# Routing block: slot-placement one-hots built five node blocks at a time, with the matching matmul and semaphore counts

A Trainium2 kernel in raw Bass, reviewed for correctness before it was run.

## The reference

~~~python
import numpy as np
import jax
import jax.numpy as jnp
def _softmax(x, axis=-1):
    return jax.nn.softmax(x, axis=axis)
def _gelu(x):
    return jax.nn.gelu(x, approximate=True)
def _silu(x):
    return jax.nn.silu(x)
def _sigmoid(x):
    return jax.nn.sigmoid(x)
def _layernorm(x, axis=-1, eps=1e-05):
    m = jnp.mean(x, axis=axis, keepdims=True)
    v = jnp.var(x, axis=axis, keepdims=True)
    return (x - m) / jnp.sqrt(v + eps)
def _scatter_add(tgt, idx, src, axis=0):
    return tgt.at[idx].add(src)
def _segment_sum(src, seg, n):
    return jax.ops.segment_sum(src, seg, n)
kernel_name = 'mk_gnn_ffn_d1_gnn_r16_c94e8f'
def setup_inputs(seed: int=0):
    np.random.seed(seed)
    _w = jnp.asarray
    def _rec_inputs():
        import jax
        import jax.numpy as jnp
        _gk = jax.random.key(seed)
        x = -0.000364 + 1 * jax.random.normal(jax.random.fold_in(_gk, 1), (3125, 768), jnp.float32)
        src = jax.random.randint(jax.random.fold_in(_gk, 2), (50000,), 0, 3125, jnp.int32)
        dst = jax.random.randint(jax.random.fold_in(_gk, 3), (50000,), 0, 3125, jnp.int32)
        _o = jnp.argsort(dst, stable=True)
        src = src[_o]
        dst = dst[_o]
        return (x, src, dst)
    x, src, dst = _rec_inputs()
    def _L0_gnn_setup():
        import jax, jax.numpy as jnp
        import numpy as np
        N = 1250
        E_RAND = 20000
        NEG_SLOPE = 0.2
        def gat_layer(x, W, a_src, a_dst, bias, src, dst, heads, out_c, concat):
            n = x.shape[0]
            h = (x @ W).reshape(n, heads, out_c)
            al_s = jnp.einsum('nhc,hc->nh', h, a_src)
            al_d = jnp.einsum('nhc,hc->nh', h, a_dst)
            e = jax.nn.leaky_relu(al_s[src] + al_d[dst], NEG_SLOPE)
            m = jax.ops.segment_max(e, dst, num_segments=n)
            ex = jnp.exp(e - m[dst])
            z = jax.ops.segment_sum(ex, dst, num_segments=n)
            alpha = ex / (z[dst] + 1e-16)
            msg = h[src] * alpha[:, :, None]
            out = jax.ops.segment_sum(msg, dst, num_segments=n)
            out = out.reshape(n, heads * out_c) if concat else out.mean(axis=1)
            return out + bias
        key = jax.random.key(seed)
        ks = jax.random.split(key, 10)
        x = jax.random.normal(ks[0], (N, 768), dtype=jnp.float32)
        src = jax.random.randint(ks[1], (E_RAND,), 0, N)
        dst = jax.random.randint(ks[2], (E_RAND,), 0, N)
        loop = jnp.arange(N)
        edge_index = jnp.stack([jnp.concatenate([src, loop]), jnp.concatenate([dst, loop])])
        s = 1.0 / np.sqrt(768.0)
        W1 = jax.random.normal(ks[3], (768, 768), dtype=jnp.float32) * s
        a_src1 = jax.random.normal(ks[4], (8, 96), dtype=jnp.float32) * 0.1
        a_dst1 = jax.random.normal(ks[5], (8, 96), dtype=jnp.float32) * 0.1
        b1 = jnp.zeros((768,), dtype=jnp.float32)
        W2 = jax.random.normal(ks[6], (768, 768), dtype=jnp.float32) * s
        a_src2 = jax.random.normal(ks[7], (1, 768), dtype=jnp.float32) * 0.1
        a_dst2 = jax.random.normal(ks[8], (1, 768), dtype=jnp.float32) * 0.1
        b2 = jnp.zeros((768,), dtype=jnp.float32)
        return {'x': x, 'edge_index': edge_index, 'W1': W1, 'a_src1': a_src1, 'a_dst1': a_dst1, 'b1': b1, 'W2': W2, 'a_src2': a_src2, 'a_dst2': a_dst2, 'b2': b2}
    _L0_gnn_all = _L0_gnn_setup()
    _L0_gnn_in = {k: v for k, v in _L0_gnn_all.items() if k in ('W1', 'a_src1', 'a_dst1', 'b1', 'W2', 'a_src2', 'a_dst2', 'b2')}
    del _L0_gnn_all
    def _L0_ffn_setup():
        import jax, jax.numpy as jnp
        import numpy as np
        B, T, C, H, E, TOPK, DR = (2, 128, 768, 192, 8, 2, 24)
        def _normalize(v, axis=-1, eps=1e-12):
            return v / jnp.maximum(jnp.linalg.norm(v, axis=axis, keepdims=True), eps)
        key = jax.random.key(seed)
        ks = jax.random.split(key, 16)
        std = 0.02
        n = lambda k, shape, s=std: (s * jax.random.normal(k, shape)).astype(jnp.float32)
        emb = jax.random.normal(ks[3], (E, DR), dtype=jnp.float32)
        emb = emb / (jnp.linalg.norm(emb, axis=-1, keepdims=True) + 1e-08)
        return {'x': jax.random.normal(ks[0], (B, T, C), dtype=jnp.float32), 'router_w': n(ks[1], (E, C)), 'probe_w': n(ks[2], (DR, C)), 'router_emb': emb, 'fatigue': jnp.zeros((E,), jnp.float32), 'energy': jnp.ones((E,), jnp.float32), 'w_fast1': n(ks[4], (E, C, H)), 'w_slow1': n(ks[5], (E, C, H)), 'h_fast1': n(ks[6], (E, C, H), 0.005), 'm_gate1': jax.random.uniform(ks[7], (E,), dtype=jnp.float32), 'b1': jnp.zeros((E, H), jnp.float32), 'w_fast2': n(ks[8], (E, H, C)), 'w_slow2': n(ks[9], (E, H, C)), 'h_fast2': n(ks[10], (E, H, C), 0.005), 'm_gate2': jax.random.uniform(ks[11], (E,), dtype=jnp.float32), 'b2': jnp.zeros((E, C), jnp.float32)}
    _L0_ffn_all = _L0_ffn_setup()
    _L0_ffn_in = {k: v for k, v in _L0_ffn_all.items() if k in ('router_w', 'probe_w', 'router_emb', 'fatigue', 'energy', 'w_fast1', 'w_slow1', 'h_fast1', 'm_gate1', 'b1', 'w_fast2', 'w_slow2', 'h_fast2', 'm_gate2', 'b2')}
    del _L0_ffn_all
    return {'x': x, 'src': src, 'dst': dst, 'L0_gnn_W1': _L0_gnn_in['W1'], 'L0_gnn_a_src1': _L0_gnn_in['a_src1'], 'L0_gnn_a_dst1': _L0_gnn_in['a_dst1'], 'L0_gnn_b1': _L0_gnn_in['b1'], 'L0_gnn_W2': _L0_gnn_in['W2'], 'L0_gnn_a_src2': _L0_gnn_in['a_src2'], 'L0_gnn_a_dst2': _L0_gnn_in['a_dst2'], 'L0_gnn_b2': _L0_gnn_in['b2'], 'L0_ffn_router_w': _L0_ffn_in['router_w'], 'L0_ffn_probe_w': _L0_ffn_in['probe_w'], 'L0_ffn_router_emb': _L0_ffn_in['router_emb'], 'L0_ffn_fatigue': _L0_ffn_in['fatigue'], 'L0_ffn_energy': _L0_ffn_in['energy'], 'L0_ffn_w_fast1': _L0_ffn_in['w_fast1'], 'L0_ffn_w_slow1': _L0_ffn_in['w_slow1'], 'L0_ffn_h_fast1': _L0_ffn_in['h_fast1'], 'L0_ffn_m_gate1': _L0_ffn_in['m_gate1'], 'L0_ffn_b1': _L0_ffn_in['b1'], 'L0_ffn_w_fast2': _L0_ffn_in['w_fast2'], 'L0_ffn_w_slow2': _L0_ffn_in['w_slow2'], 'L0_ffn_h_fast2': _L0_ffn_in['h_fast2'], 'L0_ffn_m_gate2': _L0_ffn_in['m_gate2'], 'L0_ffn_b2': _L0_ffn_in['b2']}
def reference(x, src, dst, L0_gnn_W1, L0_gnn_a_src1, L0_gnn_a_dst1, L0_gnn_b1, L0_gnn_W2, L0_gnn_a_src2, L0_gnn_a_dst2, L0_gnn_b2, L0_ffn_router_w, L0_ffn_probe_w, L0_ffn_router_emb, L0_ffn_fatigue, L0_ffn_energy, L0_ffn_w_fast1, L0_ffn_w_slow1, L0_ffn_h_fast1, L0_ffn_m_gate1, L0_ffn_b1, L0_ffn_w_fast2, L0_ffn_w_slow2, L0_ffn_h_fast2, L0_ffn_m_gate2, L0_ffn_b2):
    import jax
    import jax.numpy as jnp
    def _L0_gnn_ref(x, edge_index, W1, a_src1, a_dst1, b1, W2, a_src2, a_dst2, b2):
        import jax, jax.numpy as jnp
        import numpy as np
        N = 1250
        E_RAND = 20000
        NEG_SLOPE = 0.2
        def gat_layer(x, W, a_src, a_dst, bias, src, dst, heads, out_c, concat):
            n = x.shape[0]
            h = (x @ W).reshape(n, heads, out_c)
            al_s = jnp.einsum('nhc,hc->nh', h, a_src)
            al_d = jnp.einsum('nhc,hc->nh', h, a_dst)
            e = jax.nn.leaky_relu(al_s[src] + al_d[dst], NEG_SLOPE)
            m = jax.ops.segment_max(e, dst, num_segments=n)
            ex = jnp.exp(e - m[dst])
            z = jax.ops.segment_sum(ex, dst, num_segments=n)
            alpha = ex / (z[dst] + 1e-16)
            msg = h[src] * alpha[:, :, None]
            out = jax.ops.segment_sum(msg, dst, num_segments=n)
            out = out.reshape(n, heads * out_c) if concat else out.mean(axis=1)
            return out + bias
        src, dst = (edge_index[0], edge_index[1])
        h = gat_layer(x, W1, a_src1, a_dst1, b1, src, dst, heads=8, out_c=96, concat=True)
        h = jax.nn.elu(h)
        out = gat_layer(h, W2, a_src2, a_dst2, b2, src, dst, heads=1, out_c=768, concat=False)
        return out
    def _L0_ffn_ref(x, router_w, probe_w, router_emb, fatigue, energy, w_fast1, w_slow1, h_fast1, m_gate1, b1, w_fast2, w_slow2, h_fast2, m_gate2, b2):
        import jax, jax.numpy as jnp
        import numpy as np
        B, T, C, H, E, TOPK, DR = (2, 128, 768, 192, 8, 2, 24)
        def _normalize(v, axis=-1, eps=1e-12):
            return v / jnp.maximum(jnp.linalg.norm(v, axis=axis, keepdims=True), eps)
        Bd, Td, Cd = x.shape
        logits = jnp.einsum('btc,ec->bte', x, router_w)
        tok_proxy = x.mean(axis=-1, keepdims=True)
        router_gain = jnp.linalg.norm(router_emb, axis=-1)
        base_bias = 0.02 * tok_proxy
        gain_bias = 0.02 * tok_proxy * router_gain
        tok_unit = _normalize(jnp.einsum('btc,dc->btd', x, probe_w))
        align_bias = 0.02 * jnp.einsum('btd,ed->bte', tok_unit, _normalize(router_emb))
        logits = logits + base_bias + gain_bias + align_bias + 0.1 * energy - 0.1 * fatigue
        g, idx = jax.lax.top_k(logits, TOPK)
        gates = jax.nn.softmax(g, axis=-1)
        N = Bd * Td
        gates_full = jnp.zeros((N, E), x.dtype).at[jnp.arange(N)[:, None], idx.reshape(N, TOPK)].set(gates.reshape(N, TOPK))
        flat_x = x.reshape(N, Cd)
        def body(acc, p):
            wf1, ws1, hf1, mg1, bb1, wf2, ws2, hf2, mg2, bb2, ge = p
            W1 = wf1 + mg1 * ws1 + hf1
            h = jnp.square(jnp.maximum(flat_x @ W1 + bb1, 0.0))
            W2 = wf2 + mg2 * ws2 + hf2
            y = h @ W2 + bb2
            return (acc + ge[:, None] * y, None)
        out, _ = jax.lax.scan(body, jnp.zeros((N, Cd), x.dtype), (w_fast1, w_slow1, h_fast1, m_gate1, b1, w_fast2, w_slow2, h_fast2, m_gate2, b2, gates_full.T))
        return out.reshape(Bd, Td, Cd)
    edge_index = jnp.stack([src, dst])
    x = x + _L0_gnn_ref(_layernorm(x, axis=-1), edge_index, L0_gnn_W1, L0_gnn_a_src1, L0_gnn_a_dst1, L0_gnn_b1, L0_gnn_W2, L0_gnn_a_src2, L0_gnn_a_dst2, L0_gnn_b2)
    x = x + _L0_ffn_ref(_layernorm(x, axis=-1)[None], L0_ffn_router_w, L0_ffn_probe_w, L0_ffn_router_emb, L0_ffn_fatigue, L0_ffn_energy, L0_ffn_w_fast1, L0_ffn_w_slow1, L0_ffn_h_fast1, L0_ffn_m_gate1, L0_ffn_b1, L0_ffn_w_fast2, L0_ffn_w_slow2, L0_ffn_h_fast2, L0_ffn_m_gate2, L0_ffn_b2)[0]
    return x
_drawn_inputs = setup_inputs
def setup_inputs(seed=0):
    import zlib
    import numpy as np
    out = dict(_drawn_inputs(seed))
    spreads = {'L0_gnn_b1': (0.0, 0.1),
     'L0_gnn_b2': (0.0, 0.1),
     'L0_ffn_fatigue': (0.0, 0.49),
     'L0_ffn_energy': (1.0, 0.555),
     'L0_ffn_b1': (0.0, 0.382),
     'L0_ffn_b2': (0.0, 0.1)}
    factors = {'L0_gnn_a_dst2': 2.677, 'L0_ffn_probe_w': 6.951, 'L0_ffn_router_emb': 7.343}
    for name, (base, spread) in spreads.items():
        noise = np.random.default_rng([zlib.crc32(name.encode()), seed]).standard_normal(out[name].shape)
        drawn = base * np.exp(spread * noise) if base else spread * noise
        out[name] = jnp.asarray(drawn.astype(out[name].dtype))
    for name, factor in factors.items():
        out[name] = (out[name] * factor).astype(out[name].dtype)
    return out
~~~

## The kernel before

This version passed the check below.

Parts that the change does not touch are left out, as marked.

~~~python
import concourse.bass as bass
from concourse import mybir
from contextlib import ExitStack
P = 128
N, C, E = 3125, 768, 50000
NB = -(-N // P)
NP = NB * P
KC = C // P
NT = 392
EP = NT * P
RING = 14
UN = 14
BATCH = 7
AHEAD = 4
WIN = 64
WIN_BITS = 6
GUESS = 0x5f3759df
NW = NP // WIN
WPB = P // WIN
TURNS = NT // UN
PICKS = 6
LOOKS = 3
PER = PICKS // LOOKS
GATHERS = UN - PICKS
GT = 8
GROUPS = NT // GT
GPB = 4
LOOK_BLOCKS = GROUPS // GPB
FB = LOOK_BLOCKS + 4
GF = 4
FIRST_GROUPS = (LOOK_BLOCKS + 2) * GPB
LOOKED = FIRST_GROUPS * GF
PACE = 8
SCORES_FROM = 5
QUOTA = 3
ROW_GROUPS = ((0, 4), (4, 4), (8, 4), (12, 4), (16, 4), (20, 2), (22, 2), (24, 1))
LO = 2 * GPB
# ... lines 38 to 40 left out
US = 7
SCAN_AT = 8
STORES_BEFORE1 = 10
EARLY = 8
OPEN_AT1 = 15
HEADS = (8, 1)
ROW = 776
HALF = ROW // 2
HC = ROW // 8
CHUNK = C // 2
ZC = 8
NE, HID, DR = 8, 192, 24
EH = NE * HID
W1_UNITS = EH * KC // C
UNITS = W1_UNITS + 2 * NE
LATE = UNITS - EARLY
SB = 5
XB = 4
RB = 7
PLACES = 4
TOP = 2
HB = HID - P
TILES = (TOP * NP + NE * (P - 1)) // P
TU = 3
RW = NE + DR + NE + 1
NEG = -1e30
SLOPE = 0.2
LN_EPS = 1e-5
f32, i32, u32, u16, bf16 = mybir.dt.float32, mybir.dt.int32, mybir.dt.uint32, mybir.dt.uint16, mybir.dt.bfloat16
ALU = mybir.AluOpType
ACT = mybir.ActivationFunctionType
AX = mybir.AxisListType.X
# ... lines 73 to 88 left out
def gnn_ffn(nc, io, out):
    with ExitStack() as ctx:
        def sb(name, shape, dt=f32):
            return ctx.enter_context(nc.sbuf_tensor(name, shape, dt))
        part_sems, parts_run = [], [0]
        ids = sorted(nc.free_semaphores)
        def sem(name):
            half = len(ids) // 2
            assert len(part_sems) < half
            part_sems.append(nc.alloc_semaphore(name=name, num=ids[parts_run[0] % 2 * half + len(part_sems)]))
# ... lines 99 to 104 left out
        def dram(name, shape):
            return nc.dram_tensor(name, shape, f32).ap()
        score_tab = dram("score_tab", (NP, HEADS[0]))
        lo_rows = nc.dram_tensor("lo_rows", (EP,), bf16).ap()
# ... lines 109 to 173 left out
        acc = ctx.enter_context(nc.psum_tensor("acc", [P, 4, 512], f32))
        tps = ctx.enter_context(nc.psum_tensor("tps", [P, 2, 512], f32))
        mps = ctx.enter_context(nc.psum_tensor("mps", [P, 2, 512], f32))
# ... lines 177 to 216 left out
        def attention_weights(st, l, k, j, w, vec, prod):
            H = HEADS[l]
# ... lines 219 to 225 left out
        KEPT = at[0]
# ... lines 227 to 245 left out
        def features():
            H = HEADS[0]
            L = "_f0"
# ... lines 249 to 265 left out
            LP = NT // 4
# ... lines 267 to 292 left out
            with nc.Block() as block:
# ... lines 294 to 329 left out
                def _(pool):
# ... lines 331 to 341 left out
                    for b in range(NB):
                        pool.indirect_dma_start(near[:, b, :].bitcast(i32), None, io["dst_rows"],
                                                bass.IndirectOffsetOnAxis(ap=tile_i[:, b:b + 1], axis=0)).then_inc(near_in[b // SB], 16)
                    pool.wait_ge(open_set, 1)
                    pool.indirect_dma_start(open_rows.bitcast(i32)[0:NW, :], None, io["dst_rows"],
                                            bass.IndirectOffsetOnAxis(ap=open_tile[0:NW, 0:1], axis=0)).then_inc(open_in, 16)
                @block.vector
                def _(dve):
                    st = Steps(dve, chain_v)
                    V = nc.vector
# ... lines 352 to 406 left out
                    def compared(g):
                        dve.wait_ge(near_in[g], 16 * SB)
                        for j in range(SB):
                            b = g * SB + j
# ... lines 411 to 561 left out
        def features_next():
            H = HEADS[0]
            L = "_f1"
# ... lines 565 to 582 left out
            with nc.Block() as block:
# ... lines 584 to 614 left out
                def _(dve):
                    st = Steps(dve, chain_v)
                    V = nc.vector
# ... lines 618 to 706 left out
        def products_scores_first():
            H = HEADS[0]
            L = "_p"
# ... lines 710 to 721 left out
            EW = NT * 8
# ... lines 723 to 727 left out
            W = H * NB
# ... lines 729 to 733 left out
            R = NT // 4
# ... lines 735 to 737 left out
            with nc.Block() as block:
# ... lines 739 to 781 left out
                def _(pe):
# ... lines 783 to 824 left out
                    steps = {(LOOK_BLOCKS, 5): lambda: carry_out(0, dst_s[:, NT - 1, :]),
                             (LOOK_BLOCKS + 1, 1): lambda: carry_back(0, 2),
                             (FB + 1, 0): lambda: carry_out(1, peak[:, NT - 1, :]),
                             (FB + 1, 1): lambda: carry_back(1, 0),
                             (FB + 3, 1): lambda: carry_out(2, top[:, 0, :]),
                             (FB + 3, 2): lambda: carry_back(2, 1),
                             (NB - 1, 0): lambda: weights_out(0),
                             (NB - 1, 1): lambda: weights_out(1),
                             (NB - 1, 2): lambda: weights_out(2),
                             (NB - 1, 3): lambda: weights_out(3),
                             (NB - 1, 4): lambda: weights_out(4),
                             (NB - 1, 5): lambda: weights_out(5)}
                    def before_chunk(b):
                        return lambda k: steps[b, k]() if (b, k) in steps else None
                    for b in range(LOOK_BLOCKS, NB):
                        products(b, b % 2, late_lookups(b) if LOOK_BLOCKS + 2 <= b < FB else before_chunk(b))
# ... lines 841 to 881 left out
                def _(dve):
                    st = Steps(dve, chain_v)
                    V = nc.vector
# ... lines 885 to 896 left out
                    def picks(G, j, g, n):
                        dve.wait_ge(lo_in[g], n * 16 + 16)
                        dve.sem_inc(tick_v, 1)
                        V.tensor_scalar(pick[j], lo_b[g], pcol, None, ALU.is_equal).then_inc(pick_ready, 1)
                    def masked(G, j):
                        st.step(V.tensor_tensor(mask, iota_f[:, 0:NB].unsqueeze(1).to_broadcast([P, GF, NB]),
                                                hi_s[:, ds(G * GF, GF)].unsqueeze(2).to_broadcast([P, GF, NB]), ALU.is_equal))
                        dve.wait_ge(look_ps, G + 1)
                        dve.sem_inc(tick_v, 1)
                        for a in range(2):
                            ins = V.tensor_tensor(prod[:, a * 2 * W:(a + 1) * 2 * W].rearrange("p (t h n) -> p t h n", t=2, h=H),
                                                  look[j][:, a, 0:2 * W].rearrange("p (t h n) -> p t h n", t=2, h=H),
                                                  mask[:, a * 2:(a + 1) * 2, :].unsqueeze(2).to_broadcast([P, 2, H, NB]), ALU.mult)
                        st.step(ins)
                        dve.sem_inc(look_used, 1)
# ... lines 912 to 962 left out
        def products_scores():
            L = "_q"
# ... lines 965 to 996 left out
            R = NT // 4
            rows = spot_r(4 * P).rearrange("p (c n) -> p c n", c=4)
            look = (tps, mps)
            with nc.Block() as block:
# ... lines 1001 to 1024 left out
                def _(sp):
# ... lines 1026 to 1042 left out
                    for G in range(GROUPS - LO1):
                        sp.wait_ge(pick_ready, G + 1)
                        sp.dma_start(lo_b[G % LO1], lo_rows[(G + LO1) * (GT * P):(G + LO1 + 1) * (GT * P)].partition_broadcast(P)
                                     ).then_inc(lo_in[G % LO1], 16)
                        if G % 2 == 1 and loaded < US:
                            load(loaded)
                            loaded += 1
                        if G == SCAN_AT:
                            sp.wait_ge(first_st, 16 * NB)
                            sp.dma_start(first_s, first_val[1].rearrange("(p t) h -> p (t h)", p=P)).then_inc(first_in, 16)
                        if G >= SCAN_AT and (G - SCAN_AT) * LATE >= (stored + 1) * GPB1 * NB:
                            store(stored)
                            stored += 1
# ... lines 1056 to 1073 left out
                def _(pe):
# ... lines 1075 to 1093 left out
                    with pe.Fori(0, LOOK_BLOCKS1 // 2) as i:
                        for j in range(2):
                            products(i * 2 + j, j, lambda k: lookup(i * LO1 + (j * GPB1 + turn_of[k]), (j * GPB1 + turn_of[k]) % 2) if k in turn_of else None)
                    lookup(GROUPS - 1, 0)
                    def carry_out(n, col):
# ... lines 1099 to 1109 left out
                    def openings_out():
                        pe.wait_ge(open_in, 16)
                        nc.tensor.transpose(tps[:, 1, 0:NW], open_rows[0:NW, :], ident[0:NW, 0:NW]).then_inc(open_ps, 1)
                    steps = {(LOOK_BLOCKS1, 0): lambda: carry_out(0, dst_s[:, NT - 1:NT]),
                             (LOOK_BLOCKS1, 1): lambda: carry_back(0, 2),
                             (LOOK_BLOCKS1, 4): lambda: carry_out(1, peak_s[:, NT - 1:NT]),
                             (LOOK_BLOCKS1, 5): lambda: carry_back(1, 0),
                             (LOOK_BLOCKS1 + 1, 2): lambda: carry_out(2, top[:, 0:1]),
                             (LOOK_BLOCKS1 + 1, 3): lambda: carry_back(2, 1),
                             (LOOK_BLOCKS1 + 5, 0): weights_out,
                             (LOOK_BLOCKS1 + 6, 3): openings_out}
                    def before_chunk(b):
                        return lambda k: steps[b, k]() if (b, k) in steps else None
                    for b in range(LOOK_BLOCKS1, LOOK_BLOCKS1 + 7):
                        products(b, b % 2, before_chunk(b))
                    first = LOOK_BLOCKS1 + 7
                    assert first % 2 == 1 and (NB - first) % 2 == 0
                    with pe.Fori(0, (NB - first) // 2) as i:
                        for j in range(2):
                            products(i * 2 + (first + j), (first + j) % 2, lambda k: None)
                @block.scalar
                def _(act):
# ... lines 1132 to 1156 left out
                    for b in range(NB):
                        if b + 1 < NB:
                            slot(b + 1, (b + 1) % 2)
                        while j < LATE and j * NB < (b + 1) * LATE:
                            scale(j)
                            j += 1
# ... lines 1163 to 1176 left out
                def _(dve):
                    st = Steps(dve, chain_v)
                    V = nc.vector
# ... lines 1180 to 1190 left out
                    def picks(G, j, g, n):
                        dve.wait_ge(lo_in[g], n * 16 + 16)
                        dve.sem_inc(tick_v, 1)
                        V.tensor_scalar(pick[j], lo_b[g], pcol, None, ALU.is_equal).then_inc(pick_ready, 1)
                    def masked(G, j):
                        st.step(V.tensor_tensor(mask, iota_f[:, 0:NB].unsqueeze(1).to_broadcast([P, GT, NB]),
                                                hi_s[:, ds(G * GT, GT)].unsqueeze(2).to_broadcast([P, GT, NB]), ALU.is_equal))
                        dve.wait_ge(look_ps, G + 1)
                        dve.sem_inc(tick_v, 1)
                        for a in range(2):
                            ins = V.tensor_tensor(prod[:, a * 12 * NB:(a + 1) * 12 * NB].rearrange("p (t c n) -> p t c n", t=4, c=3),
                                                  look[j][:, a, 0:12 * NB].rearrange("p (t c n) -> p t c n", t=4, c=3),
                                                  mask[:, a * 4:(a + 1) * 4, :].unsqueeze(2).to_broadcast([P, 4, 3, NB]), ALU.mult)
                        st.step(ins)
                        dve.sem_inc(look_used, 1)
# ... lines 1206 to 1241 left out
        def aggregate():
            H = HEADS[0]
            L = "_a0"
# ... lines 1245 to 1254 left out
            with nc.Block() as block:
# ... lines 1256 to 1265 left out
                def _(dve):
                    V = nc.vector
                    near = iota_ps.unsqueeze(1)
                    def hots(i, j):
                        first = i * UN + j * BATCH
                        if i > 0:
                            dve.wait_ge(batch_mm, i * 2 + j)
                        V.tensor_tensor(onehot[:, j * BATCH:(j + 1) * BATCH, :], near.to_broadcast([P, BATCH, WIN]),
                                        dst_rel[:, first:first + BATCH].unsqueeze(2).to_broadcast([P, BATCH, WIN]),
                                        ALU.is_equal).then_inc(hot_ready, 1)
                    def weights(i):
                        if i >= 2:
                            dve.wait_ge(msg_ready, (i - 1) * UN)
                        V.tensor_copy(ex_ps[i % 2], ex[:, i * UN:(i + 1) * UN, :]).then_inc(ex_set, 1)
                    def messages(i, j):
                        if j == 0:
                            dve.wait_ge(ex_set, i + 2)
                        for k in range(j * BATCH, (j + 1) * BATCH):
                            dve.wait_ge(row_in[k], i * 16 + 16)
                            r3 = rows[k].rearrange("p (h c) -> p h c", h=H)
                            V.tensor_tensor(r3, r3, ex_ps[i % 2][:, k, :].unsqueeze(2).to_broadcast([P, H, HC]),
                                            ALU.mult).then_inc(msg_ready, 1)
                    V.tensor_copy(iota_ps, iota_f[:, 0:WIN]).then_inc(ex_set, 1)
                    dve.wait_ge(ex_set, 1)
                    hots(0, 0)
                    hots(0, 1)
                    weights(0)
                    V.tensor_tensor(hot_x, near.to_broadcast([P, NW, WIN]),
                                    dst_open[:, :].unsqueeze(2).to_broadcast([P, NW, WIN]), ALU.is_equal).then_inc(table_ready, 1)
                    for i in range(TURNS):
                        for j in range(2):
                            if i > 0:
                                hots(i, j)
                            if j == 1 and i < TURNS - 1:
                                weights(i + 1)
                            messages(i, j)
                @block.tensor
                def _(pe):
                    def sums(hot, k, bank, start):
                        row = rows[k]
                        for c in range(WPB):
                            m = nc.tensor.matmul(acc[c * WIN:(c + 1) * WIN, bank, 0:HALF], hot, row[:, c * HALF:(c + 1) * HALF],
                                                 start=start, stop=True, skip_group_check=True)
                            if c == 0 and not start and k % BATCH == 0:
                                m.then_inc(batch_mm, 1)
                        return m
# ... lines 1312 to 1343 left out
                    with pe.Fori(0, TURNS) as i:
                        pe.load(bits_reg, open_bits[0:1, ds(i, 1)])
                        bits = pe.snap(bits_reg[0], min_val=0, max_val=(1 << UN) - 1)
                        for k in range(0, UN, 2):
# ... lines 1348 to 1352 left out
                            with pe.Else():
# ... lines 1354 to 1357 left out
                                with pe.Else():
                                    added(i, k, 0)
                                    added(i, k + 1, 0)
                    nc.tensor.matmul(tps[0:32, 0, 0:1], iota_f[:, 0:32], iota_f[:, 0:1], start=True, stop=True,
                                     skip_group_check=True).then_inc(open_mm, 1)
                @block.scalar
# ... lines 1364 to 1388 left out
        def aggregate_rows():
            L = "_a1"
# ... lines 1391 to 1410 left out
            ex, bias = spot(NT), spot(C)
            xs = [spot(C) for _ in range(XB)]
            part = spot(1)
            rows = msg_rows + [spot(ROW) for _ in range(RING - len(msg_rows))]
# ... lines 1415 to 1423 left out
            with nc.Block() as block:
# ... lines 1425 to 1435 left out
                def _(sp):
                    sp.dma_start(bias, io["b2g"].partition_broadcast(P)).then_inc(bias_in, 16)
                    def load(b):
                        if b >= XB:
                            sp.wait_ge(x_used, b - XB + 1)
                        sp.dma_start(xs[b % XB], io["x"][b * P:(b + 1) * P, :]).then_inc(x_in[b % XB], 16)
                    for dst, src in ((emb_all, io["emb"].rearrange("a b -> (a b)").partition_broadcast(P)),
                                     (emb8[0:NE, :], io["emb"]), (probe[0:DR, :], io["probe_w"]),
# ... lines 1444 to 1463 left out
                def _(dve):
                    V = nc.vector
# ... lines 1466 to 1476 left out
                    def next_hot(q):
                        if q < NW:
                            if q >= 3:
                                dve.wait_ge(open_mm, q - 1)
                            V.tensor_scalar(next_x[q % 2], iota_f[:, 0:WIN], dst_open[:, q:q + 1], ex_open[:, q:q + 1],
                                            ALU.is_equal, ALU.mult).then_inc(open_ready, 1)
                    dve.sem_inc(flushed, 1)
                    next_hot(1)
# ... lines 1485 to 1520 left out
                    def summed(b):
                        x, r, z, s = xs[b % XB], raw[b % 2], raw[b % 2][:, C:C + 1], mid_stats[:, b, :]
                        dve.wait_ge(x_in[b % XB], b // XB * 16 + 16)
                        st.step(V.tensor_tensor(row_ps, halves(x), bias_ps, ALU.add), x_used)
# ... lines 1525 to 1567 left out
                def _(pe):
                    def sums(hot, k, bank, start):
                        row = rows[k]
                        for c in range(WPB):
                            n = CHUNK + ZC if c == WPB - 1 else CHUNK
                            m = nc.tensor.matmul(acc[c * WIN:(c + 1) * WIN, bank, 0:n], hot, row[:, c * CHUNK:c * CHUNK + n],
                                                 start=start, stop=True, skip_group_check=True)
                            if c == 0 and not start and k % BATCH == 0:
                                m.then_inc(batch_mm, 1)
                        return m
# ... lines 1578 to 1649 left out
                    pe.wait_ge(lg_ready, NW)
                    nc.tensor.matmul(tps[0:32, 1, 400:401], iota_f[:, 0:32], iota_f[:, 0:1], start=True, stop=True,
                                     skip_group_check=True).then_inc(open_mm, 1)
                    router(NW)
# ... lines 1654 to 1658 left out
                def _(act):
                    act.wait_ge(table_ready, 1)
                    for i in range(TURNS):
                        for j in range(2):
                            n, first = i * 2 + j, i * UN + j * BATCH
                            if n > 0:
                                act.wait_ge(hot_ready, n)
                            for k in range(BATCH):
                                ins = nc.scalar.activation(gaps[j][:, k, :], iota_f[:, 0:WIN], ACT.Abs,
                                                           bias=neg_dst[:, first + k:first + k + 1])
                            ins.then_inc(apart, 1)
                            act.wait_ge(apart, n + 1)
                            if i > 0:
                                act.wait_ge(batch_mm, n)
                            for k in range(BATCH):
                                ins = nc.scalar.activation(onehot[:, j * BATCH + k, :], gaps[j][:, k, :], ACT.Relu,
                                                           bias=ex[:, first + k:first + k + 1],
                                                           scale=neg_ex[:, first + k:first + k + 1])
                            ins.then_inc(hot_ready, 1)
        slots = wgf[:, 0:3 * TILES].rearrange("p (c t) -> p c t", c=3)
        b1_all = wgf[:, 200:200 + EH]
        def route():
            L = "_r"
            unit_in, chain_v = sem("unit_in" + L), sem("dve" + L)
            g_sq, g_rt, g_d, g_e, sel_ready, rank_ps = (sem(n + L) for n in ("g_sq", "g_rt", "g_d", "g_e", "sel", "rank_ps"))
            tri_set, tick_p, b1_in, place_ready, place_used = (sem(n + L) for n in ("tri_set", "tick_p", "b1_in", "place", "place_used"))
            def cutter(of):
                at = [0]
                def spot(n):
                    at[0] += n
                    assert at[0] <= of.shape[1], (at[0], of.shape)
                    return of[:, at[0] - n:at[0]]
                return spot
            spot = cutter(edges[:, 0:4 * NT * 8 - NE * C])
            v3 = [spot(NB * NE).rearrange("p (b n) -> p b n", b=NB) for _ in range(5)]
            v1 = [spot(NB) for _ in range(5)]
            idx = spot(NB * NE).bitcast(u32).rearrange("p (b n) -> p b n", b=NB)
            nine = spot(4 * NE)
            token, gate = spot(NB), [spot(NB) for _ in range(TOP)]
            slot_lo, slot_hi = ([spot(NB) for _ in range(TOP)] for _ in range(2))
            sqp = spot(NB * DR).rearrange("p (b n) -> p b n", b=NB)
            xs = cutter(work)
            tri, ones = xs(P), xs(P)
            hot_lo, hot_hi = [xs(P) for _ in range(PLACES)], [xs(2 * TILES) for _ in range(PLACES)]
            texp, tcmp = xs(TILES + 1), xs(TILES * NE)
            slots_ps = tps[:, 0, 0:2 * TILES]
            with nc.Block() as block:
                @block.sync
                def _(sp):
                    def unit(j):
                        place, at = (big, j) if j < W1_UNITS + NE else (w2b, j - W1_UNITS - NE)
                        sp.dma_start(place[:, at * C:(at + 1) * C],
                                     unit_sum[j:j + 1, :, :].rearrange("a p n -> (a p) n")).then_inc(unit_in, 16)
                    sp.dma_start(b1_all, io["b1"].partition_broadcast(P)).then_inc(b1_in, 16)
                    for j in range(UNITS):
                        unit(j)
                    sp.wait_ge(unit_in, 16 * UNITS)
                    sp.wait_ge(b1_in, 16)
                @block.gpsimd
                def _(pool):
                    st = Steps(pool, tick_p)
                    nc.gpsimd.iota(token, pattern=[[P, NB]], base=1, channel_multiplier=1, allow_small_or_imprecise_dtypes=True)
                    st.step(nc.gpsimd.memset(tri, 1.0))
                    nc.gpsimd.affine_select(out=tri, in_=tri, compare_op=ALU.is_gt, fill=0.0, base=0,
                                            pattern=[[1, P]], channel_multiplier=-1)
                    nc.gpsimd.memset(ones, 1.0).then_inc(tri_set, 1)
                @block.tensor
                def _(pe):
                    pe.wait_ge(tri_set, 1)
                    pe.wait_ge(sel_ready, 1)
                    nc.tensor.matmul(mps[:, 0, 0:NB * NE], tri, v3[4].rearrange("p b n -> p (b n)"), start=True, stop=True)
                    nc.tensor.matmul(mps[:, 1, 0:NB * NE], ones, v3[4].rearrange("p b n -> p (b n)"), start=True,
                                     stop=True).then_inc(rank_ps, 1)
                    for n in range(TOP * NB):
                        pe.wait_ge(place_ready, n + 1)
                        nc.tensor.matmul(slots_ps, hot_lo[n % PLACES], hot_hi[n % PLACES], start=(n == 0),
                                         stop=(n == TOP * NB - 1)).then_inc(place_used, 1)
                @block.scalar
                def _(act):
                    act.wait_ge(g_sq, 1)
                    nc.scalar.activation(v1[0], v1[0], ACT.Sqrt).then_inc(g_rt, 1)
                    act.wait_ge(g_d, 1)
                    nc.scalar.activation(v1[1], v1[1], ACT.Exp).then_inc(g_e, 1)
                @block.vector
                def _(dve):
                    st = Steps(dve, chain_v)
                    V = nc.vector
                    wide = lambda v, n: v.unsqueeze(2).to_broadcast([P, n, NE])
                    row = lambda v, n: v.unsqueeze(1).to_broadcast([P, n, NE])
                    pr = logits[:, :, NE:NE + DR]
                    st.step(V.tensor_tensor(sqp, pr, pr, ALU.mult))
                    V.tensor_reduce(v1[0], sqp, AX, ALU.add).then_inc(g_sq, 1)
                    V.tensor_tensor(v3[0], logits[:, :, 0:NE], row(const8, NB), ALU.add)
                    st.step(V.tensor_tensor(v3[1], row(gain, NB), wide(logits[:, :, RW - 1], NB), ALU.mult))
                    st.step(V.tensor_tensor(v3[0], v3[0], v3[1], ALU.add))
                    dve.wait_ge(g_rt, 1)
                    st.step(V.tensor_scalar_max(v1[0], v1[0], 1e-12))
                    st.step(V.reciprocal(v1[0], v1[0]))
                    st.step(V.tensor_tensor(v3[1], logits[:, :, NE + DR:RW - 1], wide(v1[0], NB), ALU.mult))
                    st.step(V.tensor_tensor(v3[0], v3[0], v3[1], ALU.add))
                    for b in range(NB):
                        ins = V.max(v3[2][:, b, :], v3[0][:, b, :])
                    st.step(ins)
                    for b in range(NB):
                        ins = V.max_index(idx[:, b, :], v3[2][:, b, :], v3[0][:, b, :])
                    st.step(ins)
                    st.step(V.tensor_copy(v3[3], idx))
                    for c in range(TOP):
                        ins = V.tensor_tensor(v3[c], row(iota_f[:, 0:NE], NB), wide(v3[3][:, :, c], NB), ALU.is_equal)
                    st.step(ins)
                    V.tensor_tensor(v3[4], v3[0], v3[1], ALU.add).then_inc(sel_ready, 1)
                    V.tensor_tensor(v1[1], v3[2][:, :, 1], v3[2][:, :, 0], ALU.subtract).then_inc(g_d, 1)
                    st.step(V.memset(v1[4], 1.0))
                    dve.wait_ge(g_e, 1)
                    st.step(V.tensor_scalar_add(v1[2], v1[1], 1.0))
                    st.step(V.reciprocal(v1[2], v1[2]))
                    V.tensor_copy(gate[0], v1[2])
                    V.tensor_tensor(gate[1], v1[1], v1[2], ALU.mult)
                    dve.wait_ge(rank_ps, 1)
                    tot, run_tot = v3[2], v3[3]
                    st.step(V.tensor_copy(tot.rearrange("p b n -> p (b n)"), mps[:, 1, 0:NB * NE]))
                    for e in range(NE):
                        ins = V.tensor_tensor_scan(run_tot[:, :, e], v1[4], tot[:, :, e], 0.0, ALU.mult, ALU.add)
                    st.step(ins)
                    st.step(V.tensor_tensor(tot, run_tot, tot, ALU.subtract))
                    st.step(V.tensor_tensor(tot.rearrange("p b n -> p (b n)"), tot.rearrange("p b n -> p (b n)"),
                                            mps[:, 0, 0:NB * NE], ALU.add))
                    n_i, n_t, n_run, n_base = (nine[:, j * NE:(j + 1) * NE] for j in range(4))
                    st.step(V.tensor_scalar_add(n_i.bitcast(i32), run_tot[:, NB - 1, :], float(P - 1)))
                    st.step(V.tensor_single_scalar(n_i.bitcast(i32), n_i.bitcast(i32), 7, ALU.logical_shift_right))
                    st.step(V.tensor_copy(n_t, n_i.bitcast(i32)))
                    st.step(V.tensor_tensor_scan(n_run, v1[4][:, 0:NE], n_t, 0.0, ALU.mult, ALU.add))
                    st.step(V.tensor_tensor(n_base, n_run, n_t, ALU.subtract))
                    st.step(V.tensor_scalar(n_base, n_base, float(P), None, ALU.mult))
                    st.step(V.tensor_tensor(tot, tot, row(n_base, NB), ALU.add))
                    for c in range(TOP):
                        st.step(V.tensor_tensor(v3[c], v3[c], tot, ALU.mult))
                        st.step(V.tensor_reduce(v1[c], v3[c], AX, ALU.add))
                        st.step(V.tensor_copy(slot_idx[:, c, :], v1[c]))
                        st.step(V.tensor_single_scalar(slot_hi[c].bitcast(i32), slot_idx[:, c, :], 7, ALU.logical_shift_right))
                        st.step(V.tensor_copy(slot_hi[c], slot_hi[c].bitcast(i32)))
                        st.step(V.scalar_tensor_tensor(slot_lo[c], slot_hi[c], -float(P), v1[c], ALU.mult, ALU.add))
                    for n in range(TOP * NB):
                        b, c = n // TOP, n % TOP
                        if n >= PLACES:
                            dve.wait_ge(place_used, n - PLACES + 1)
                        V.tensor_scalar(hot_lo[n % PLACES], iota_f[:, :], slot_lo[c][:, b:b + 1], None, ALU.is_equal)
                        for j, value in enumerate((token, gate[c])):
                            ins = V.tensor_scalar(hot_hi[n % PLACES][:, j * TILES:(j + 1) * TILES], iota_f[:, 0:TILES],
                                                  slot_hi[c][:, b:b + 1], value[:, b:b + 1], ALU.is_equal, ALU.mult)
                        ins.then_inc(place_ready, 1)
                    cmp = tcmp[0:1, 0:TILES * (NE - 1)].rearrange("p (t e) -> p t e", e=NE - 1)
                    st.step(V.tensor_tensor(cmp, iota_f[0:1, 0:TILES].unsqueeze(2).to_broadcast([1, TILES, NE - 1]),
                                            n_run[0:1, 0:NE - 1].unsqueeze(1).to_broadcast([1, TILES, NE - 1]), ALU.is_ge))
                    st.step(V.tensor_reduce(texp[0:1, 0:TILES], cmp, AX, ALU.add))
                    V.memset(tile_exp[:, 0:1], 0)
                    V.tensor_copy(tile_exp[:, 1:TILES + 1], texp[0:1, 0:TILES])
                    dve.wait_ge(place_used, TOP * NB)
                    V.tensor_scalar(slots[:, 0, :].bitcast(i32), slots_ps[:, 0:TILES], -0.75, 0.25, ALU.add, ALU.max)
                    st.step(V.tensor_scalar_add(v1[3][:, 0:1], token[:, 0:1], float(NP)))
                    st.step(V.tensor_scalar(slots[:, 2, :], slots_ps[:, 0:TILES], 0.5, v1[3][:, 0:1], ALU.is_lt, ALU.mult))
                    st.step(V.scalar_tensor_tensor(slots[:, 2, :], slots_ps[:, 0:TILES], -0.75, slots[:, 2, :], ALU.add, ALU.add))
                    V.tensor_copy(slots[:, 2, :].bitcast(i32), slots[:, 2, :])
                    V.tensor_copy(slots[:, 1, :], slots_ps[:, TILES:2 * TILES])
        def experts():
            L = "_e"
            xT_ps, xT_ready, h_ps, h_used, hid_ready, hT_ps, hT_ready, y_ps, y_ready = (
                sem(n + L) for n in ("xT_ps", "xT_ready", "h_ps", "h_used", "hid", "hT_ps", "hT_ready", "y_ps", "y_ready"))
            x_in = [sem(f"x_in{k}" + L) for k in range(TU)]
            y_st = [[sem(f"y_st{c}{k}" + L) for k in range(TU)] for c in range(2)]
            chain_v, tick_v, y_free = sem("dve" + L), sem("tick_v" + L), sem("y_free" + L)
            W = HID + 1
            at = [0]
            def spot(n):
                at[0] += n
                assert at[0] <= 6 * C
                return edges[:, at[0] - n:at[0]]
            x_rows = [spot(C) for _ in range(TU)]
            xTs = [work[:, k * C:(k + 1) * C].rearrange("p (k n) -> p k n", k=KC) for k in range(TU)]
            y_rows = [ring[:, k * C:(k + 1) * C] for k in range(TU)]
            pre, hid, hT = [spot(HID) for _ in range(TU)], [spot(W) for _ in range(TU)], [spot(2 * P) for _ in range(TU)]
            n_turns = TILES // TU
            assert n_turns * TU == TILES
            with nc.Block() as block:
                @block.gpsimd
                def _(pool):
                    pool.sem_inc(xT_ps, TU)
                    pool.sem_inc(y_free, TU)
                    def gather(t):
                        pool.indirect_dma_start(x_rows[t % TU], None, mid_norm,
                                                bass.IndirectOffsetOnAxis(ap=slots[:, 0, t:t + 1].bitcast(i32), axis=0)
                                                ).then_inc(x_in[t % TU], 16)
                    def added(t):
                        pool.wait_ge(y_ready, t + TU + 1)
                        for c in range(2):
                            if t > 0:
                                pool.wait_ge(y_st[c][(t - 1) % TU], 16 * ((t - 1) // TU + 1))
# ... lines 1856 to 1860 left out
                    for t in range(TU):
                        gather(t)
                    for t in range(TILES):
                        if t + TU < TILES:
                            pool.wait_ge(xT_ps, t + TU + 1)
                            gather(t + TU)
                        if t > 0:
                            added(t - 1)
                    added(TILES - 1)
                    for c in range(2):
                        for k in range(TU):
# ... lines 1872 to 1961 left out
                def _(dve):
                    V = nc.vector
# ... lines 1964 to 1966 left out
                    with dve.Fori(0, n_turns) as i:
# ... lines 1968 to 1970 left out
                        for k in range(TU):
                            t = i * TU + k
                            gate = slots[:, 1, ds(t, 1)]
                            dve.wait_ge(h_ps, t + 1)
                            dve.sem_inc(tick_v, 1)
                            st.step(V.tensor_tensor(pre[k], acc[:, 2, 0:HID], b1_all[:, ds(e[k] * HID, HID)], ALU.add))
                            dve.sem_inc(h_used, 1)
                            V.tensor_copy(hid[k][:, HID:W], gate)
                            st.step(V.scalar_tensor_tensor(pre[k], pre[k], 0.0, pre[k], ALU.max, ALU.mult))
                            V.tensor_scalar(hid[k][:, 0:HID], pre[k], gate, None, ALU.mult).then_inc(hid_ready, 1)
                    st.done(n_turns)
        run(setup)
# ... lines 1983 to 1990 left out
INPUTS = dict(x="x", W0="L0_gnn_W1", a_src0="L0_gnn_a_src1", a_dst0="L0_gnn_a_dst1", b1g="L0_gnn_b1",
              W1="L0_gnn_W2", a_src1="L0_gnn_a_src2", a_dst1="L0_gnn_a_dst2", b2g="L0_gnn_b2",
              emb="L0_ffn_router_emb", probe_w="L0_ffn_probe_w", fatigue="L0_ffn_fatigue", energy="L0_ffn_energy")
def kernel(**inputs):
# ... lines 1995 to 2030 left out
    io = {k: nc.dram_tensor("in_" + k, a.shape, mybir.dt.from_np(a.dtype), kind="ExternalInput").ap()
          for k, a in arrays.items()}
    out = [nc.dram_tensor(f"out_rows{c}", (NP + P, C // 2), f32, kind="ExternalOutput").ap() for c in range(2)]
# ... lines 2034 to 2037 left out
~~~

## The change

The routing step scatters each token's index and gate into expert slots by multiplying one-hot matrices on the tensor engine. The old code built them for one node block and one choice at a time, with three small vector instructions for each of 50 placements. The new code builds them for `SB` = 5 blocks in one go with broadcast `tensor_tensor` instructions, sharing a tile-match mask `in_tile` between the token half and the gate half. This makes 10 batches in double-buffered `hot_lo` and `hot_hi`, with five matmuls and one `place_used` increment per batch.

~~~diff
--- before.py
+++ after.py
@@ -1698,9 +1698,11 @@
             slot_lo, slot_hi = ([spot(NB) for _ in range(TOP)] for _ in range(2))
             sqp = spot(NB * DR).rearrange("p (b n) -> p b n", b=NB)
             xs = cutter(work)
             tri, ones = xs(P), xs(P)
-            hot_lo, hot_hi = [xs(P) for _ in range(PLACES)], [xs(2 * TILES) for _ in range(PLACES)]
+            hot_lo = [xs(SB * P).rearrange("p (b n) -> p b n", b=SB) for _ in range(2)]
+            hot_hi = [xs(SB * 2 * TILES).rearrange("p (b n) -> p b n", b=SB) for _ in range(2)]
+            in_tile = xs(SB * TILES).rearrange("p (b n) -> p b n", b=SB)
             texp, tcmp = xs(TILES + 1), xs(TILES * NE)
             slots_ps = tps[:, 0, 0:2 * TILES]
             with nc.Block() as block:
                 @block.sync
@@ -1728,12 +1730,14 @@
                     pe.wait_ge(sel_ready, 1)
                     nc.tensor.matmul(mps[:, 0, 0:NB * NE], tri, v3[4].rearrange("p b n -> p (b n)"), start=True, stop=True)
                     nc.tensor.matmul(mps[:, 1, 0:NB * NE], ones, v3[4].rearrange("p b n -> p (b n)"), start=True,
                                      stop=True).then_inc(rank_ps, 1)
-                    for n in range(TOP * NB):
+                    for n in range(TOP * NB // SB):
                         pe.wait_ge(place_ready, n + 1)
-                        nc.tensor.matmul(slots_ps, hot_lo[n % PLACES], hot_hi[n % PLACES], start=(n == 0),
-                                         stop=(n == TOP * NB - 1)).then_inc(place_used, 1)
+                        for j in range(SB):
+                            m = nc.tensor.matmul(slots_ps, hot_lo[n % 2][:, j, :], hot_hi[n % 2][:, j, :], start=(n == 0 and j == 0),
+                                                 stop=(n == TOP * NB // SB - 1 and j == SB - 1))
+                        m.then_inc(place_used, 1)
                 @block.scalar
                 def _(act):
                     act.wait_ge(g_sq, 1)
                     nc.scalar.activation(v1[0], v1[0], ACT.Sqrt).then_inc(g_rt, 1)
@@ -1797,24 +1801,27 @@
                         st.step(V.tensor_copy(slot_idx[:, c, :], v1[c]))
                         st.step(V.tensor_single_scalar(slot_hi[c].bitcast(i32), slot_idx[:, c, :], 7, ALU.logical_shift_right))
                         st.step(V.tensor_copy(slot_hi[c], slot_hi[c].bitcast(i32)))
                         st.step(V.scalar_tensor_tensor(slot_lo[c], slot_hi[c], -float(P), v1[c], ALU.mult, ALU.add))
-                    for n in range(TOP * NB):
-                        b, c = n // TOP, n % TOP
-                        if n >= PLACES:
-                            dve.wait_ge(place_used, n - PLACES + 1)
-                        V.tensor_scalar(hot_lo[n % PLACES], iota_f[:, :], slot_lo[c][:, b:b + 1], None, ALU.is_equal)
-                        for j, value in enumerate((token, gate[c])):
-                            ins = V.tensor_scalar(hot_hi[n % PLACES][:, j * TILES:(j + 1) * TILES], iota_f[:, 0:TILES],
-                                                  slot_hi[c][:, b:b + 1], value[:, b:b + 1], ALU.is_equal, ALU.mult)
-                        ins.then_inc(place_ready, 1)
+                    for n in range(TOP * NB // SB):
+                        c, own = n % TOP, slice(n // TOP * SB, n // TOP * SB + SB)
+                        if n >= 2:
+                            dve.wait_ge(place_used, n - 1)
+                        across = lambda v, w: v[:, own].unsqueeze(2).to_broadcast([P, SB, w])
+                        st.step(V.tensor_tensor(in_tile, iota_f[:, 0:TILES].unsqueeze(1).to_broadcast([P, SB, TILES]),
+                                                across(slot_hi[c], TILES), ALU.is_equal))
+                        V.tensor_tensor(hot_lo[n % 2], iota_f[:, :].unsqueeze(1).to_broadcast([P, SB, P]),
+                                        across(slot_lo[c], P), ALU.is_equal)
+                        V.tensor_tensor(hot_hi[n % 2][:, :, 0:TILES], in_tile, across(token, TILES), ALU.mult)
+                        V.tensor_tensor(hot_hi[n % 2][:, :, TILES:2 * TILES], in_tile, across(gate[c], TILES),
+                                        ALU.mult).then_inc(place_ready, 1)
                     cmp = tcmp[0:1, 0:TILES * (NE - 1)].rearrange("p (t e) -> p t e", e=NE - 1)
                     st.step(V.tensor_tensor(cmp, iota_f[0:1, 0:TILES].unsqueeze(2).to_broadcast([1, TILES, NE - 1]),
                                             n_run[0:1, 0:NE - 1].unsqueeze(1).to_broadcast([1, TILES, NE - 1]), ALU.is_ge))
                     st.step(V.tensor_reduce(texp[0:1, 0:TILES], cmp, AX, ALU.add))
                     V.memset(tile_exp[:, 0:1], 0)
                     V.tensor_copy(tile_exp[:, 1:TILES + 1], texp[0:1, 0:TILES])
-                    dve.wait_ge(place_used, TOP * NB)
+                    dve.wait_ge(place_used, TOP * NB // SB)
                     V.tensor_scalar(slots[:, 0, :].bitcast(i32), slots_ps[:, 0:TILES], -0.75, 0.25, ALU.add, ALU.max)
                     st.step(V.tensor_scalar_add(v1[3][:, 0:1], token[:, 0:1], float(NP)))
                     st.step(V.tensor_scalar(slots[:, 2, :], slots_ps[:, 0:TILES], 0.5, v1[3][:, 0:1], ALU.is_lt, ALU.mult))
                     st.step(V.scalar_tensor_tensor(slots[:, 2, :], slots_ps[:, 0:TILES], -0.75, slots[:, 2, :], ALU.add, ALU.add))
~~~

## The check

The check is the build for the chip, then a run in the instruction-level simulator with its race detector on. The run must end, and the outputs must be finite and agree with the reference within bounds. The ways it can end:

A. it passes
B. a data race: two accesses to the same memory (SBUF, PSUM or DRAM) that nothing orders, a PSUM bank conflict among them
C. a semaphore race: a wait that different increments can meet, or an increment or clear that is not ordered with a wait and can change what the wait sees
D. deadlock or hang: instructions wait on each other for ever, whether the build finds the cycle, the simulator stops, or the run times out
E. NaN or inf turns up in an output or on the way
F. wrong values: finite, but they differ from the reference by more than the check allows
G. a read of memory that was never written or still holds another tile's data, or an access out of bounds
H. the build refuses the kernel: no space, an operand or instruction that the hardware rules do not allow, or a check of the builder such as low-precision accumulation
I. the chip stops the program with an error

## The review, before the run

**Trips and indices.** NB = 25, TOP = 2, SB = 5 and TILES = 57, so `TOP * NB // SB` is 10. `c = n % TOP` and `own = slice(n // TOP * SB, ...)` cover blocks 0–4 up to 20–24 for both choices, each pair once. The lambda `across` reads `own` within the same trip. Safe.

**place_ready.** There is one increment per batch, on the last `hot_hi` write. PE waits for `n + 1`. The `hot_lo` write and the first `hot_hi` half come earlier in the same vector queue, and the old code also relied on the last instruction's increment. Safe.

**place_used.** There is one increment per batch, on the fifth matmul. Before batch n overwrites half `n % 2`, DVE waits for `n - 1`, which means batches 0..n-2 have been consumed. The final wait is for 10, and 10 increments arrive. A single engine increments each semaphore. No cycle: the first two batches need no credit.

**PSUM.** `slots_ps` is 114 columns in one bank. `start` is set only at n = 0, j = 0 and `stop` only at the last matmul. DVE reads the bank after the full `place_used` count. Safe.

**Inputs.** `slot_lo` and `slot_hi` are finished by `st.step`. `gate` precedes many later steps. `token` reaches DVE through `tri_set`, PE and `rank_ps`. Safe.

**Numerics and shapes.** Mask times token or gate gives the same fp32 products as the fused compare-and-multiply. Broadcast views match [P, 5, 57] and [P, 5, 128]. All bytes the matmuls read are written.

**Space.** The cut from `work` grows from 1738 to 3475 floats: 256 + 1280 + 1140 + 285 + 58 + 456. `experts` shows `work` to hold at least 2304. The declaration is not visible, so the `cutter` assertion could fire, or a live alias in the tail could be hit. This is a smaller risk.

**in_tile, the place that deserves the least trust.** It is a single buffer, while `hot_lo` and `hot_hi` have two. In batch n, `st.step` orders the mask write before its two readers, the `hot_hi` multiplies. Those readers are not stepped. Batch n+1 then issues `st.step(V.tensor_tensor(in_tile, ...))`, whose chain wait comes after the write and so does nothing for the earlier reads.

At n = 1 no wait stands before the write at all, so batch 0's two multiplies and the overwrite have only queue order between them. At n ≥ 2, `dve.wait_ge(place_used, n - 1)` proves batch n-2 finished, through PE's wait on `place_ready`. It says nothing of batch n-1, whose multiplies are the two instructions directly in front. This recurs on 9 of 10 batches.

The question is whether queue order on one engine counts as order for a write after a read. The Trainium skill's VectorE page says the drain does not make a same-engine read-after-write safe; it does not settle this direction.

The surrounding code behaves as if a wait is needed. In `aggregate`, `weights` waits `dve.wait_ge(msg_ready, (i - 1) * UN)` before rewriting `ex_ps[i % 2]`, although the visible readers and the incrementer are DVE itself. In `aggregate_rows`, ACT waits on its own `hot_ready` before rewriting `gaps[j]`. In the old `route`, every vector buffer that is rewritten has a step or a wait between its last reader and the new write.

`in_tile` breaks that habit. Two copies indexed by `n % 2`, covered by the existing `place_used` wait, or a wait on `place_ready` before the rewrite, would close it.

A: 0.27, B: 0.60, C: 0.01, D: 0.01, E: 0.01, F: 0.02, G: 0.01, H: 0.06, I: 0.01.

Forecast: B

## The result

The version failed with a data race.

~~~text
RaceCondition: Single-core race (core 0)
WRITE(work) without proper synchronization with prior op READ(work) which is DVE instruction #2530, but this WRITE is only synchronized with DVE instructions through #2527.
Prior Instruction I-16062 : DVE TensorTensor out=[dt.float32@work_set+1593:[[6160, 128], [114, 5], [1, 57]]] in=[dt.float32@work_set+2676:[[6160, 128], [1, 285]], dt.float32@edges_set+1382:[[12544, 128], [1, 5], [0, 57]]] op=AluOpType.mult  update:S[place_r]++1
Current Instruction I-16063 : DVE TensorTensor out=[dt.float32@work_set+2676:[[6160, 128], [1, 285]]] in=[dt.float32@iota_f_set:[[128, 128], [0, 5], [1, 57]], dt.float32@edges_set+1507:[[12544, 128], [1, 5], [0, 57]]] op=AluOpType.is_equal  update:S[dve_r]++1
~~~

## The repair

A later version passed the same check. Against the failing version:

~~~diff
--- before.py
+++ after.py
@@ -1695,19 +1695,19 @@
             idx = spot(NB * NE).bitcast(u32).rearrange("p (b n) -> p b n", b=NB)
             nine = spot(4 * NE)
             token, gate = spot(NB), [spot(NB) for _ in range(TOP)]
             slot_lo, slot_hi = ([spot(NB) for _ in range(TOP)] for _ in range(2))
             sqp = spot(NB * DR).rearrange("p (b n) -> p b n", b=NB)
             xs = cutter(work)
             tri, ones = xs(P), xs(P)
             hot_lo = [xs(SB * P).rearrange("p (b n) -> p b n", b=SB) for _ in range(2)]
             hot_hi = [xs(SB * 2 * TILES).rearrange("p (b n) -> p b n", b=SB) for _ in range(2)]
-            in_tile = xs(SB * TILES).rearrange("p (b n) -> p b n", b=SB)
+            in_tile = [xs(SB * TILES).rearrange("p (b n) -> p b n", b=SB) for _ in range(2)]
             texp, tcmp = xs(TILES + 1), xs(TILES * NE)
             slots_ps = tps[:, 0, 0:2 * TILES]
             with nc.Block() as block:
                 @block.sync
                 def _(sp):
                     def unit(j):
                         place, at = (big, j) if j < W1_UNITS + NE else (w2b, j - W1_UNITS - NE)
                         sp.dma_start(place[:, at * C:(at + 1) * C],
                                      unit_sum[j:j + 1, :, :].rearrange("a p n -> (a p) n")).then_inc(unit_in, 16)
@@ -1801,24 +1801,24 @@
                         st.step(V.tensor_copy(slot_idx[:, c, :], v1[c]))
                         st.step(V.tensor_single_scalar(slot_hi[c].bitcast(i32), slot_idx[:, c, :], 7, ALU.logical_shift_right))
                         st.step(V.tensor_copy(slot_hi[c], slot_hi[c].bitcast(i32)))
                         st.step(V.scalar_tensor_tensor(slot_lo[c], slot_hi[c], -float(P), v1[c], ALU.mult, ALU.add))
                     for n in range(TOP * NB // SB):
                         c, own = n % TOP, slice(n // TOP * SB, n // TOP * SB + SB)
                         if n >= 2:
                             dve.wait_ge(place_used, n - 1)
                         across = lambda v, w: v[:, own].unsqueeze(2).to_broadcast([P, SB, w])
-                        st.step(V.tensor_tensor(in_tile, iota_f[:, 0:TILES].unsqueeze(1).to_broadcast([P, SB, TILES]),
+                        st.step(V.tensor_tensor(in_tile[n % 2], iota_f[:, 0:TILES].unsqueeze(1).to_broadcast([P, SB, TILES]),
                                                 across(slot_hi[c], TILES), ALU.is_equal))
                         V.tensor_tensor(hot_lo[n % 2], iota_f[:, :].unsqueeze(1).to_broadcast([P, SB, P]),
                                         across(slot_lo[c], P), ALU.is_equal)
-                        V.tensor_tensor(hot_hi[n % 2][:, :, 0:TILES], in_tile, across(token, TILES), ALU.mult)
-                        V.tensor_tensor(hot_hi[n % 2][:, :, TILES:2 * TILES], in_tile, across(gate[c], TILES),
+                        V.tensor_tensor(hot_hi[n % 2][:, :, 0:TILES], in_tile[n % 2], across(token, TILES), ALU.mult)
+                        V.tensor_tensor(hot_hi[n % 2][:, :, TILES:2 * TILES], in_tile[n % 2], across(gate[c], TILES),
                                         ALU.mult).then_inc(place_ready, 1)
                     cmp = tcmp[0:1, 0:TILES * (NE - 1)].rearrange("p (t e) -> p t e", e=NE - 1)
                     st.step(V.tensor_tensor(cmp, iota_f[0:1, 0:TILES].unsqueeze(2).to_broadcast([1, TILES, NE - 1]),
                                             n_run[0:1, 0:NE - 1].unsqueeze(1).to_broadcast([1, TILES, NE - 1]), ALU.is_ge))
                     st.step(V.tensor_reduce(texp[0:1, 0:TILES], cmp, AX, ALU.add))
                     V.memset(tile_exp[:, 0:1], 0)
                     V.tensor_copy(tile_exp[:, 1:TILES + 1], texp[0:1, 0:TILES])
                     dve.wait_ge(place_used, TOP * NB // SB)
                     V.tensor_scalar(slots[:, 0, :].bitcast(i32), slots_ps[:, 0:TILES], -0.75, 0.25, ALU.add, ALU.max)
~~~

## Which parts matter

Each of these was run through the same check:

- only the part of the repair at lines 1810 to 1810 (from `st.step(V.tensor_tensor(in_tile, iota_f[:, 0:TILES].unsqueeze(1).to_br`) of the failing version: was refused by the build ("AssertionError: tensor_tensor partition size mismatch: AP[0] has 5 partitions, AP[1] has 128 partitions /   line 1996, in gnn_ffn: run(route) /   line 101, in run: part(*args)")
- only the part of the repair at lines 1814 to 1815 (from `V.tensor_tensor(hot_hi[n % 2][:, :, 0:TILES], in_tile, across(token, T`) of the failing version: was refused by the build ("AssertionError: tensor_tensor partition size mismatch: AP[0] has 128 partitions, AP[1] has 5 partitions /   line 1996, in gnn_ffn: run(route) /   line 101, in run: part(*args)")
- the repair without its part at lines 1704 to 1704 (from `in_tile = xs(SB * TILES).rearrange("p (b n) -> p b n", b=SB)`) of the failing version: was refused by the build ("AssertionError: tensor_tensor partition size mismatch: AP[0] has 5 partitions, AP[1] has 128 partitions /   line 1996, in gnn_ffn: run(route) /   line 101, in run: part(*args)")

## Why

The change adds one buffer that the old loop did not have. The old `tensor_scalar` compared and multiplied in one instruction, so every buffer it wrote was read only by the tensor engine, and `place_used` covered the reuse. The new loop puts the match mask in `in_tile`, a single buffer that the vector engine writes once and reads twice in each batch.

In one batch the vector engine issues four compute instructions:

1. the mask, `st.step(V.tensor_tensor(in_tile, ...))`
2. the write of `hot_lo[n % 2]`
3. the token half of `hot_hi[n % 2]`, which reads `in_tile`
4. the gate half, which reads `in_tile` and carries `.then_inc(place_ready, 1)`

The step orders instruction 1 before its readers. Nothing makes the vector engine wait for 3 and 4 before the next batch issues its own instruction 1 into the same bytes. `if n >= 2:` skips the wait altogether at n = 1. For later n, `dve.wait_ge(place_used, n - 1)` proves that batch n-2 is consumed, not batch n-1.

The message is the passage from batch 0 to batch 1, as the offsets show. In `work`, `tri` and `ones` take 256 floats, the two `hot_lo` 1280 and the two `hot_hi` 1140, so `in_tile` starts at 2676. The prior instruction writes at 1593 = 1536 + 57, the gate half of `hot_hi[0]`. Its broadcast operand at `edges` 1382 is `gate[0]`, block 0, which makes it n = 0. The current instruction writes 2676 and reads `edges` 1507, which is `slot_hi[1]`, block 0, so n = 1.

Read #2530 is instruction 4 of batch 0. Three places back is its instruction 1, and "only synchronized with DVE instructions through #2527" matches the step on that mask write, if these four are numbered consecutively.

The repair makes `in_tile` a list of two and indexes it by `n % 2`. At n = 1 the write goes to a copy that no batch has read. At n >= 2 the copy was last read in batch n-2. The existing wait now suffices: the gate half of n-2 raised `place_ready`, PE waited for it, and PE's fifth matmul raised `place_used`. The token half carries no increment and stands before the gate half in the same queue; the passing run shows that the check takes it as covered too.

This is a cure, not a silencing: the same bytes are no longer rewritten without a wait that follows their readers. All three edited places form one edit. The runs of parts were all refused by the build with a partition size mismatch, because each indexed `in_tile` while its declaration was still a single view: `in_tile[n % 2]` on the unsplit view gives an operand of 5 partitions. They show that the indexed uses need the split declaration and say nothing more about the race.

No line of the repair is unrelated, and the rest of the change passes unaltered beside it. A wait on `place_ready` for n before the mask write would also follow the readers, at the price of a stall; this was not run. The evidence does not show the other batch boundaries reported; the message names this one alone. By the code they have the same gap.

## On a chip

Nothing shown settles whether a chip would give wrong values here. The Trainium skill's VectorE page measures stale data for a same-engine read-after-write with no semaphore, but gives no measurement for an instruction that overwrites what an earlier instruction reads, and here both instructions walk the same 285 elements in the same order. What is certain is that the check demands an explicit order.

## The review in hindsight

The review named the right buffer, the right pair of instructions and the right letter. The deciding step was to ask what each wait proves about `in_tile`: "It says nothing of batch n-1, whose multiplies are the two instructions directly in front." It also saw that the step's wait "comes after the write and so does nothing for the earlier reads", and that at n = 1 no wait stands before the write. The tool reported exactly that boundary.

The doubt it left open, whether queue order on one engine counts for a write after a read, could not be closed from a skill page. It leaned on the habit of the surrounding code, such as the wait on `msg_ready` before `ex_ps[i % 2]` is rewritten, and that was sound evidence. Its proposed cure, two copies indexed by `n % 2` under the existing `place_used` wait, is the repair that passed. The space worry did not come true: the cut from `work` passed the build, and the repair's further 285 floats passed too.

## What to carry to other kernels

When a fused instruction is split and an intermediate buffer appears inside a double-buffered loop, count the copies of that buffer against what the loop's wait proves. A wait that shows no more than that batch n-2 is done does not cover a single copy that batch n-1 still reads. A step after a write orders its later readers; it does not put that write after the readers of the previous trip, and here the check did not take queue order on one engine as order for a rewrite. If the scratch buffer gets the same number of copies as its neighbours, check that the wait which frees them also follows the last reader of that scratch copy, and change its declaration and every use together.
